# A change to a kernel

A Trainium2 kernel in raw Bass. Each change is traced through the code before it is run; then its result is given, and at the end why.

## The inputs

From the reference program:

~~~python
kernel_name = 'mk_conv_preact_d2_conv_nhwc768_r2_3e757d'
~~~

The reference program's inputs, by name, type and shape:

~~~text
x: float32 [4, 32, 32, 384]
L0_conv_in_proj_w: float32 [384, 384]
L0_conv_conv_w: float32 [192, 1, 3, 3]
L0_conv_conv_b: float32 [192]
L0_conv_x_proj_w: float32 [4, 56, 192]
L0_conv_dt_projs_w: float32 [4, 192, 24]
L0_conv_dt_projs_b: float32 [4, 192]
L0_conv_A_logs: float32 [768, 16]
L0_conv_Ds: float32 [768]
L0_conv_out_norm_g: float32 [192]
L0_conv_out_norm_b: float32 [192]
L0_conv_out_proj_w: float32 [384, 192]
L1_conv_router_w: float32 [4, 384]
L1_conv_router_b: float32 [4]
L1_conv_fc1_w: float32 [4, 96, 384]
L1_conv_fc1_b: float32 [4, 96]
L1_conv_fc2_w: float32 [4, 384, 96]
L1_conv_fc2_b: float32 [4, 384]
~~~

## The kernel

This version passes the check below. Parts that the changes do not touch are left out, as marked.

~~~python
from contextlib import ExitStack
import concourse.bass as bass
from concourse import mybir
F32 = mybir.dt.float32
BF16 = mybir.dt.bfloat16
ALU = mybir.AluOpType
ACT = mybir.ActivationFunctionType
AX_X = mybir.AxisListType.X
P = 128
BATCH = 4
HW = 32
L = HW * HW
C = 384
NC = C // P
GN_GROUPS = 32
DI = 192
HALF = DI - P
N = 16
R = 24
DIRS = 4
KIND = 3
PAIRS = BATCH // 2
TT = L // P
PAD = HW + 2
EXPERTS = 4
HID = 96
BANK = 512
PIECES = 3
PR = 32
KEPT = ("wout", "gam", "bet", "wr", "rb", "w1", "b1", "w2", "b2", "spread", "eyeb", "wdt", "apar", "dpar", "mask", "ones")
PROJ = 4
UNITS = 4 * BATCH
CG = 3
NP = N // 2
STEPS = NP * CG
BLK = 8
RING = 4
CROWS = 3
TRIPLES = 3
LAG = 7
ROUNDS = 3
AHEAD = 2
LN2 = 0.693147
LOG_MAX = 80.0
Y_STORED = 16 * 3 * 4
def need(eng, semaphore, value):
    if isinstance(value, int) and value <= 0:
        return
    eng.wait_ge(semaphore, value)
def neighbours(chunk):
    assert C // GN_GROUPS <= P
    return [c for c in range(NC) if abs(c - chunk) <= 1]
def halves():
    return [slice(q * BANK, (q + 1) * BANK) for q in range(L // BANK)]
def unit_of(u):
    return u // 4, u // 2 % 2, u % 2
def chunks_of(u):
    order = [("Z", ch) for ch in range(4)] + [("BT", 0)]
    if u % 2 == 0:
        order += [("UT", ch) for ch in range(4)]
    return order + [("DUP", i) for i in range(2 * CG)]
CHUNK = {}
# ... lines 63 to 65 left out
def chunk_slot(what, i):
    return {"Z": 0, "BT": 4, "UT": 5, "DUP": 17}[what] + i
def u_load(b, what):
    return 3 * b + ("flat", "turned", "skip").index(what)
def load_rows(sp, d, keep, shared, u):
    b, o, s = unit_of(u)
    rows = keep["rows"]
    sp.dma_start(rows[0:R], d["xd"][b, o, 2 * PR + s * PR:2 * PR + s * PR + R]).then_inc(shared["rows_in"], 16)
    sp.dma_start(rows[PR:PR + N], d["xd"][b, o, s * PR:s * PR + N]).then_inc(shared["rows_in"], 16)
def load_u(sp, d, keep, shared, b, o):
    part = slice(b % 2 * HALF, (b % 2 + 1) * HALF)
    sp.dma_start(keep["u01"][:], d["u"][b // 2, o, b % 2]).then_inc(shared["u_in"], 16)
    for lh, q in enumerate(halves()):
        sp.dma_start(keep["u2"][lh * HALF:(lh + 1) * HALF], d["u"][b // 2, o, 2, part, q]).then_inc(shared["u_in"], 16)
def head(nc, d, keep, keep_from, shared):
    with ExitStack() as ctx:
        def sb(name, shape, dt=F32):
            return ctx.enter_context(nc.sbuf_tensor("h_" + name, shape, dt))
        def sem(name):
            return ctx.enter_context(nc.semaphore("h_" + name))
        eye, gavg = keep["eye"], keep["gavg"]
# ... lines 87 to 92 left out
        xn = sb("xn", [P, 2, NC, L])
# ... lines 94 to 107 left out
        big = [ctx.enter_context(nc.psum_tensor(f"h_big{i}", [P, L], F32)) for i in range(2)]
        pz = [ctx.enter_context(nc.psum_tensor(f"h_pz{i}", [P, BANK], F32)) for i in range(2)]
        pst = ctx.enter_context(nc.psum_tensor("h_pst", [P, BANK], F32))
        weights_in = {name: sem(f"{name}_in") for name in ("eye", "gavg", "win", "conv_p", "wx")}
# ... lines 112 to 121 left out
        xn_ready = sem("xn_ready")
# ... lines 123 to 134 left out
        U_STORED = 16 * 2 * KIND
        block = ctx.enter_context(nc.Block())
        def xd(pair, k):
            return pair * PROJ + k
        def use_t(b, c):
            return b * NC + c if b < 3 else b * NC + c + KIND
        def use_x(pair, kind):
            return 3 * NC + kind if pair == 0 else BATCH * NC + KIND + kind
        def use_p(pair, k):
            return BATCH * NC + PAIRS * KIND + xd(pair, k)
# ... lines 145 to 155 left out
            def store_z(pair):
                sp.wait_ge(z_ready, TT * (pair + 1))
                sp.dma_start(d["sz"][pair], zt[:]).then_inc(z_out, 16)
            def weights(**tiles):
                for name, t in tiles.items():
                    sp.dma_start(t[:], d[name]).then_inc(weights_in[name], 16)
# ... lines 162 to 200 left out
        def _(pe):
            pe.wait_ge(weights_in["eye"], 16)
            def big_for(use):
                if use >= 2:
                    pe.wait_ge(*emptied[use - 2])
                return big[use % 2]
            def transposes(b):
                pe.wait_ge(x_in[b], 16)
                for c in range(NC):
                    buf = big_for(use_t(b, c))
                    for t in range(TT):
                        mm = pe.transpose(buf[:, t * P:(t + 1) * P], xin[b % 2][:, t, c * P:(c + 1) * P], eye[:])
                    mm.then_inc(turned, 1)
            def averages(b, step):
# ... lines 215 to 222 left out
                else:
                    pe.wait_ge(var_stats, b + 1 if b < 2 else BATCH)
                for co in range(NC):
                    near = neighbours(co)
# ... lines 227 to 232 left out
            def in_proj_x(pair):
                pe.wait_ge(xn_ready, 2 * (pair + 1))
                pe.wait_ge(weights_in["win"], 16)
                for kind in range(KIND):
# ... lines 237 to 247 left out
            def in_proj_z(pair, tiles):
                for t in tiles:
                    i = pair * TT + t
                    need(pe, z_ready, i - 1)
                    for b in range(2):
                        for c in range(NC):
                            mm = pe.matmul(pz[i % 2][:, b * DI:(b + 1) * DI], xn[:, b, c, t * P:(t + 1) * P], win[:, c, DI:C],
                                           start=(c == 0), stop=(c == NC - 1))
                    mm.then_inc(z_done, 1)
            def x_proj(pair, tiles):
                for k in tiles:
                    o, b = k // 2, k % 2
                    src = xct if o else xc
                    pe.wait_ge(xct_ready if o else xc_ready, KIND * (pair + 1))
                    pe.wait_ge(weights_in["wx"], 16)
                    buf = big_for(use_p(pair, k))
                    rest_rows = slice(b * HALF, (b + 1) * HALF)
                    for q in halves():
                        pe.matmul(buf[:, q], wx[:, 2 * o], src[:, b, q], start=True, stop=False)
                        mm = pe.matmul(buf[:, q], wx[rest_rows, 2 * o + 1], src[rest_rows, 2, q], start=False, stop=True)
                    mm.then_inc(xd_done, 1)
# ... lines 269 to 291 left out
        def _(act):
            def copy_xt(b):
                for c in range(NC):
                    act.wait_ge(turned, b * NC + c + 1)
                    if b >= 2:
                        act.wait_ge(xt_out[b - 2], 16)
                        act.wait_ge(xn_ready, b - 1)
                    nc.scalar.copy(xt[:, b % 2, c], big[use_t(b, c) % 2][:]).then_inc(xt_ready, 1)
            def root(b):
                act.wait_ge(var_sums, b + 1 if b < 2 else BATCH)
                nc.scalar.activation(std[:, b], pst[:, (b * 2 + 1) * NC:(b * 2 + 2) * NC], ACT.Sqrt,
                                     bias=eps[:]).then_inc(std_ready, 1)
            def fill_xpad(pair, kinds):
                act.wait_ge(borders, 1)
                for kind in kinds:
                    act.wait_ge(xh_done, pair * KIND + kind + 1)
                    need(act, convolved[kind], pair * 9)
                    nc.scalar.copy(xpad[:, kind, 1:HW + 1, 1:HW + 1],
                                   big[use_x(pair, kind) % 2][:].rearrange("p (h w) -> p h w", h=HW)).then_inc(xpad_ready, 1)
            def silu_z(pair, tiles):
                for t in tiles:
                    i = pair * TT + t
                    act.wait_ge(z_done, i + 1)
                    need(act, z_out, 16 * pair)
                    nc.scalar.activation(zt[:, t], pz[i % 2][:, 0:2 * DI], ACT.Silu).then_inc(z_ready, 1)
            def silu_conv(pair, kind):
                act.wait_ge(weights_in["conv_p"], 16)
                act.wait_ge(convolved[kind], (pair + 1) * 9)
                need(act, u_out, U_STORED * pair)
                need(act, xct_ready, KIND * pair)
                need(act, xd_done, PROJ * pair)
                nc.scalar.activation(xc[:, kind], acc[:, kind], ACT.Silu, bias=conv_p[:, kind, 9:10]).then_inc(xc_ready, 1)
            def take_xd(pair, k):
                i = xd(pair, k)
                act.wait_ge(xd_done, i + 1)
                need(act, xd_out[i % 2], 16 * (i // 2))
                nc.scalar.copy(dbl[:, i % 2], big[use_p(pair, k) % 2][:]).then_inc(xd_taken, 1)
            copy_xt(0)
            copy_xt(1)
# ... lines 331 to 371 left out
        def _(dve):
            chain = ctx.enter_context(nc.semaphore("h_chain"))
            links = [0]
            def link(ins):
                links[0] += 1
                ins.then_inc(chain, 1)
                dve.wait_ge(chain, links[0])
            link(nc.vector.memset(eps[:], 1e-5))
            def channel_stats(b):
                for c in range(NC):
                    dve.wait_ge(xt_ready, b * NC + c + 1)
                    for h, q in enumerate(halves()):
                        last = nc.vector.bn_stats(st[:, c, h], xt[:, b % 2, c, q])
                    link(last)
                    last = nc.vector.bn_aggr(mv[:, b, c], st[:, c].rearrange("p a s -> p (a s)"))
                last.then_inc(chan_stats, 1)
            def about_group(b):
                dve.wait_ge(chan_stats, b + 1)
                dve.wait_ge(mean_sums, b + 1)
                link(nc.vector.tensor_copy(gmean[:, b], pst[:, b * 2 * NC:(b * 2 + 1) * NC]))
                link(nc.vector.tensor_tensor(dev[:, b], mv[:, b, :, 0], gmean[:, b], ALU.subtract))
                link(nc.vector.tensor_tensor(dev[:, b], dev[:, b], dev[:, b], ALU.mult))
                nc.vector.tensor_tensor(chan_var[:, b], mv[:, b, :, 1], dev[:, b], ALU.add).then_inc(var_stats, 1)
            def normalise(b):
                dve.wait_ge(std_ready, b + 1)
                link(nc.vector.reciprocal(rstd[:, b], std[:, b]))
                need(dve, z_done, TT * (b // 2))
                for c in range(NC):
                    last = nc.vector.tensor_scalar(xn[:, b % 2, c], xt[:, b % 2, c], gmean[:, b, c:c + 1],
                                                   rstd[:, b, c:c + 1], ALU.subtract, ALU.mult)
                last.then_inc(xn_ready, 1)
            channel_stats(0)
            about_group(0)
# ... lines 405 to 422 left out
        def _(pool):
            nc.gpsimd.memset(xpad[:], 0.0).then_inc(borders, 1)
            for pair in range(PAIRS):
                for kind in range(KIND):
                    pool.wait_ge(xc_ready, pair * KIND + kind + 1)
                    need(pool, u_out, U_STORED * pair)
                    need(pool, xd_done, PROJ * pair)
                    nc.gpsimd.tensor_copy(xct[:, kind].rearrange("p (w h) -> p h w", w=HW),
                                          xc[:, kind].rearrange("p (h w) -> p h w", h=HW)).then_inc(xct_ready, 1)
def scan(nc, d, keep, ys, shared):
    with ExitStack() as ctx:
        def sb(name, shape, dt=F32):
            return ctx.enter_context(nc.sbuf_tensor("s_" + name, shape, dt))
        def sem(name):
            return ctx.enter_context(nc.semaphore("s_" + name))
        eye, mask, rows, u01, u2, wdt = (keep[k] for k in ("eye", "mask", "rows", "u01", "u2", "wdt"))
# ... lines 439 to 454 left out
        pb = ctx.enter_context(nc.psum_tensor("s_pb", [P, 2, L], F32))
        py = ctx.enter_context(nc.psum_tensor("s_py", [P, L], F32))
        py2 = ctx.enter_context(nc.psum_tensor("s_py2", [P, BANK], F32))
        pm = ctx.enter_context(nc.psum_tensor("s_pm", [P, BANK], F32))
# ... lines 459 to 484 left out
        LAST = UNITS * STEPS
        U_LOADED, ROWS_LOADED = 16 * 3, 16 * 2
        def flow(s):
            return slice(None, None, -1) if s else slice(None)
        def tokens(t, blk):
            return t[:, blk::BLK]
        def build_d(eng, tt, u, piece, built):
            eng.wait_ge(chunk_taken, CHUNK[u, "BT", 0] + 1)
            need(eng, b_row, STEPS * (u - 1) + 6 * (piece + 1) if u else 0)
            rows_n = slice(4 * piece, 4 * piece + 4)
            shape = [P, 4 * BLK, HALF]
            tt(dd[:, rows_n].rearrange("p n k j -> p (n k) j"),
               bt[:, u % 2, rows_n].rearrange("p n k -> p (n k)").unsqueeze(2).broadcast_to(shape),
               mask[:].unsqueeze(1).broadcast_to(shape), ALU.mult).then_inc(built, 1)
        def round_cols(r):
            return slice(r * BANK, (r + 1) * BANK)
        def taken(b, o):
            return 2 * b + o
        @block.sync
        def _(sp):
            def load_crow(n):
                u = n // NP
                b, o, s = unit_of(u)
                need(sp, hc_ready, CG * (n - CROWS + 1))
                for par in range(2):
                    row = d["xd"][b, o, s * PR + N + 2 * (n % NP) + par]
                    sp.dma_start(crow[par * HALF:(par + 1) * HALF, n % CROWS], row.partition_broadcast(HALF))\
                      .then_inc(crow_in[n % CROWS], 16)
            def store_y(b, o):
                sp.wait_ge(y_taken, 2 * (taken(b, o) + 1))
                part = slice(b % 2 * HALF, (b % 2 + 1) * HALF)
                sp.dma_start(d["y"][b // 2, o, b % 2], y01[:]).then_inc(y_stored[b // 2], 16)
                for lh, q in enumerate(halves()):
                    sp.dma_start(d["y"][b // 2, o, 2, part, q], y2[lh * HALF:(lh + 1) * HALF]).then_inc(y_stored[b // 2], 16)
# ... lines 519 to 544 left out
        def _(pe):
# ... lines 546 to 574 left out
            def spread_b(u, i):
# ... lines 576 to 579 left out
                if i % 6 == 0:
                    piece = i // 6
                    pe.wait_ge(d_pool if piece % 2 else d_act, 2 * u + piece // 2 + 1)
                need(pe, h_ready, step - 1)
                for blk in range(BLK):
# ... lines 585 to 623 left out
        def _(act):
            def take_chunk(u, what, i):
# ... lines 626 to 638 left out
                if what == "DUP":
                    g, r = i // 2, i % 2
                    dst, src = dup[:, u % 2, g, r * BANK:(r + 1) * BANK], pm[:]
                nc.scalar.copy(dst, src).then_inc(chunk_taken, 1)
            def exponent(u, part):
                if part == 0:
                    act.wait_ge(chunk_taken, CHUNK[u, "Z", 3] + 1)
                    nc.scalar.activation(ez, zs, ACT.Abs).then_inc(abs_ready, 1)
                if part == 1:
                    act.wait_ge(abs_ready, u + 1)
                    nc.scalar.activation(ez, ez, ACT.Exp, scale=-1.0).then_inc(exp_ready, 1)
                if part == 2:
                    act.wait_ge(exp_ready, u + 1)
                    nc.scalar.activation(wz, ez, ACT.Identity, bias=1.0).then_inc(w_ready, 1)
            def logarithm(u, r):
                act.wait_ge(exp_ready, u + 1)
                act.wait_ge(chunk_taken, CHUNK[u, "DUP", 0])
                need(act, dt_ready, ROUNDS * u + r)
                nc.scalar.activation(pm[:], ez[:, round_cols(r)], ACT.Ln, bias=1.0).then_inc(ln_ready, 1)
            def build_rows(u, piece, lo, hi):
                if lo == 0:
                    act.wait_ge(chunk_taken, CHUNK[u, "BT", 0] + 1)
                    need(act, b_row, STEPS * (u - 1) + 6 * (piece + 1) if u else 0)
                for at in range(lo, min(hi, 4 * BLK)):
                    n, blk = 4 * piece + at // BLK, at % BLK
                    row = nc.scalar.activation(dd[:, n, blk], mask[:], ACT.Identity, scale=bt[:, u % 2, n, blk:blk + 1])
                if hi >= 4 * BLK:
                    row.then_inc(d_act, 1)
            def share(k):
                return 4 * BLK * k // 12
            def decay(step):
                u, i = step // STEPS, step % STEPS
                n, g = i // CG, i % CG
                b, o, s = unit_of(u)
                if n == 0:
                    act.wait_ge(chunk_taken, CHUNK[u, "DUP", 2 * g + 1] + 1)
                need(act, h_ready, step - RING + 1)
                col = ((o + 2 * s) * CG + g) * NP + n
                nc.scalar.activation(a[:, step % RING], dup[:, u % 2, g], ACT.Exp, scale=aneg[:, col:col + 1]).then_inc(a_ready, 1)
            def take_y(b):
                act.wait_ge(y_added, CG * NP * 4 * (b + 1))
                act.wait_ge(y_stored[b // 2], Y_STORED // 4 * (2 * (b % 2) + 1))
                nc.scalar.copy(y01[:], py[:]).then_inc(y_taken, 1)
                nc.scalar.copy(y2[:], py2[:]).then_inc(y_taken, 1)
            act.preload_act_table_set("natural_log_exp_and_others")
            act.wait_ge(amin_ready, 1)
# ... lines 685 to 724 left out
        def _(dve):
            def softplus(u, r, part):
                at = round_cols(r)
                count = ROUNDS * u + r + 1
                if part == 0:
                    dve.wait_ge(w_ready, u + 1)
                    dve.wait_ge(ln_ready, count)
                    nc.vector.scalar_tensor_tensor(pm[:], wz[:, at], -1.0, pm[:], ALU.add, ALU.subtract).then_inc(short_ready, 1)
                if part == 1:
                    dve.wait_ge(short_ready, count)
                    nc.vector.tensor_tensor(pm[:], ez[:, at], pm[:], ALU.subtract).then_inc(log_ready, 1)
                if part == 2:
                    dve.wait_ge(log_ready, count)
                    nc.vector.scalar_tensor_tensor(pm[:], ez[:, at], LN2, pm[:], ALU.mult, ALU.max).then_inc(floor_ready, 1)
                if part == 3:
                    dve.wait_ge(floor_ready, count)
                    nc.vector.scalar_tensor_tensor(zs[:, at], zs[:, at], 0.0, pm[:], ALU.max, ALU.add).then_inc(dt_ready, 1)
            def times_u(u):
                dve.wait_ge(dt_ready, ROUNDS * (u + 1))
                dve.wait_ge(chunk_taken, CHUNK[u - u % 2, "UT", 3] + 1)
                need(dve, b_row, STEPS * (u - 1))
                nc.vector.tensor_tensor(dtut[:, u % 2].rearrange("p k c -> p (k c)"), zs, ut[:].rearrange("p k c -> p (k c)"),
                                        ALU.mult).then_inc(dtu_ready, 1)
            def take_y(b):
                dve.wait_ge(y_added, CG * NP * (4 * b + 2))
                dve.wait_ge(u_in, U_LOADED * (u_load(b, "skip") + 1))
                if b:
                    dve.wait_ge(y_stored[(b - 1) // 2], Y_STORED // 4 * (2 * ((b - 1) % 2) + 2))
                nc.vector.scalar_tensor_tensor(y01[:], u01[:], dsum[:, 0:1], py[:], ALU.mult, ALU.add).then_inc(y_taken, 1)
                nc.vector.scalar_tensor_tensor(y2[:], u2[:], dsum[:, 1:2], py2[:], ALU.mult, ALU.add).then_inc(y_taken, 1)
            def step_h(step):
                s, n, g = step // STEPS % 2, step // CG, step % CG
                dve.wait_ge(b_row, step + 1)
                dve.wait_ge(a_ready, step + 1)
                need(dve, y_added, CG * (n - TRIPLES) + (2 if g < 2 else 3))
                f = flow(s)
                nc.vector.tensor_tensor_scan(h[:, step % (TRIPLES * CG), f], a[:, step % RING, f], pb[:, step % 2, f], 0.0,
                                             ALU.mult, ALU.add).then_inc(h_ready, 1)
# ... lines 763 to 784 left out
        def _(pool):
            def times_c(step):
                n = step // CG
                at = step % (TRIPLES * CG)
                if step % CG == 0:
                    pool.wait_ge(crow_in[n % CROWS], 32 * (n // CROWS + 1))
                pool.wait_ge(h_ready, step + 1)
                nc.gpsimd.tensor_tensor(h[:, at], h[:, at], crow[:, n % CROWS], ALU.mult).then_inc(hc_ready, 1)
            pool.wait_ge(shared["kept_in"], 16 * len(KEPT))
            build_d(pool, nc.gpsimd.tensor_tensor, 0, 1, d_pool)
# ... lines 795 to 801 left out
def add_orientations(eng, tt, ys, shared, pair):
    for kind in range(KIND):
        eng.wait_ge(shared["y0_in"], 16 * (pair + 1))
        eng.wait_ge(shared["y1_in"], 16 * (pair + 1))
        whole = ys["y0"][:, kind].rearrange("p (h w) -> p h w", h=HW)
        tt(whole, whole, ys["y1"][:, kind].rearrange("p (w h) -> p h w", w=HW), ALU.add).then_inc(shared["sum_ready"], 1)
def tail(nc, d, keep, ys, shared):
    with ExitStack() as ctx:
        def sb(name, shape, dt=F32):
            return ctx.enter_context(nc.sbuf_tensor("t_" + name, shape, dt))
        def sem(name):
            return ctx.enter_context(nc.semaphore("t_" + name))
        eye, gavg, wout, gam, bet, wr, rb, w1, b1, w2, b2, spread, eyeb = (
            keep[k] for k in ("eye", "gavg", "wout", "gam", "bet", "wr", "rb", "w1", "b1", "w2", "b2", "spread", "eyeb"))
        y0, y1 = ys["y0"], ys["y1"]
        yt = sb("yt", [P, TT, 2, DI])
# ... lines 818 to 833 left out
        x1 = sb("x1", [P, 2, NC, L])
        xn = sb("xn", [P, 2, NC, L])
        pr = sb("pr", [P, TT, EXPERTS])
        ex = sb("ex", [P, TT, EXPERTS])
        ge = sb("ge", [P, TT, EXPERTS])
        rank = sb("rank", [P, TT, EXPERTS])
        comb = sb("comb", [P, TT, EXPERTS])
        left = sb("left", [P, TT, EXPERTS])
        red = sb("red", [P, TT])
        parts = sb("parts", [P, TT, PIECES, PR], BF16)
        combt = sb("combt", [PIECES * PR, L], BF16)
        b2_hi = sb("b2_hi", [PIECES * PR, C], BF16)
        b2_mid = sb("b2_mid", [PIECES * PR, C], BF16)
        b2_rest = sb("b2_rest", [PIECES * PR, C])
        b2_parts = sb("b2_parts", [PIECES * PR, C], BF16)
        out = sb("out", [P, 4, C])
        big = [ctx.enter_context(nc.psum_tensor(f"t_big{i}", [P, L], F32)) for i in range(2)]
        small = [ctx.enter_context(nc.psum_tensor(f"t_small{i}", [P, BANK], F32)) for i in range(3)]
        stat = ctx.enter_context(nc.psum_tensor("t_stat", [P, BANK], F32))
        y0_in, y1_in, sum_ready = shared["y0_in"], shared["y1_in"], shared["sum_ready"]
        sz_in = sem("sz_in")
        xt_in = [sem(f"xt_in{b}") for b in range(BATCH)]
        yt_done = sem("yt_done")
        small_taken = sem("small_taken")
        ln_stat = sem("ln_stat")
        ln_std = sem("ln_std")
        yln = sem("yln")
        gate_ready = sem("gate_ready")
        back_done = sem("back_done")
        yg_ready = sem("yg_ready")
        op_done = sem("op_done")
        x1_ready = sem("x1_ready")
        stats = sem("stats")
        sums = sem("sums")
        std_ready = sem("std_ready")
        xn_ready = sem("xn_ready")
        lg_done = sem("lg_done")
        lg_ready = sem("lg_ready")
        ex_ready = sem("ex_ready")
        comb_ready = sem("comb_ready")
        ct_done = sem("ct_done")
        f1_done = sem("f1_done")
        gelu_ready = sem("gelu_ready")
        sp_done = sem("sp_done")
        hw_ready = sem("hw_ready")
        f2_done = sem("f2_done")
        b2_ready = sem("b2_ready")
        out_stored = [sem(f"out_stored{i}") for i in range(4)]
        block = ctx.enter_context(nc.Block())
        def stage(b):
            nxt = b + 1 < BATCH
            steps = [("F1", b, 1)]
            steps += [("STA", b + 1)] if nxt else []
            steps += [("CT", b)]
            steps += [("STB", b + 1)] if nxt else []
            steps += [("F1", b, 2), ("SP", b, 0), ("SP", b, 1), ("SP", b, 2)]
            steps += [("LG", b + 1), ("F1", b + 1, 0)] if nxt else []
            steps += [("F2", b, t) for t in range(TT)]
            steps += [("BK", 1, k) for k in range(KIND)] if b == 0 else []
            steps += [("OP", b + 2, c) for c in range(NC)] if b + 2 < BATCH else []
            return steps
        order = [("YT", 0, t) for t in range(TT)] + [("BK", 0, k) for k in range(KIND)]
        order += [("OP", 0, c) for c in range(NC)]
        order += [("OP", 1, 0), ("STA", 0), ("OP", 1, 1), ("STB", 0), ("OP", 1, 2)]
        order += [("YT", 1, t) for t in range(TT)]
        order += [("LG", 0), ("F1", 0, 0)]
        for b in range(BATCH):
            order += stage(b)
        large = [s for s in order if s[0] in ("BK", "OP", "F1", "SP")]
        little = [s for s in order if s[0] in ("YT", "CT", "F2")]
        def big_of(*step):
            return big[large.index(step) % 2]
        def small_of(*step):
            return small[little.index(step) % 3]
        def emptied(step):
            kind, b, i = step
            return {"BK": (yg_ready, b * KIND + i + 1), "OP": (x1_ready, b * NC + i + 1),
                    "F1": (gelu_ready, b * NC + i + 1), "SP": (hw_ready, b * NC + i + 1)}[kind]
        @block.sync
        def _(sp):
            sp.dma_start(sz[:].rearrange("p t b c -> p t (b c)"), d["sz"][0]).then_inc(sz_in, 16)
            sp.dma_start(xt[0], d["xt"][0].rearrange("c p l -> p c l")).then_inc(xt_in[0], 16)
            sp.wait_ge(shared["y_stored"][1], Y_STORED)
            sp.wait_ge(yt_done, TT)
            sp.dma_start(y0[:], d["y"][1, 0].rearrange("t p l -> p t l")).then_inc(y0_in, 16)
# ... lines 919 to 922 left out
            for b in range(BATCH):
                for t in range(TT):
                    i = b * TT + t
                    sp.wait_ge(small_taken, little.index(("F2", b, t)) + 1)
                    sp.dma_start(d["out"][b, t * P:(t + 1) * P, :], out[:, i % 4]).then_inc(out_stored[i % 4], 16)
                    if t == 0 and b + 2 < BATCH:
# ... lines 929 to 933 left out
        def _(pe):
            def y_to_tokens(pair, t):
                if t == 0:
                    pe.wait_ge(sum_ready, KIND * (pair + 1))
                for kind in range(KIND):
                    mm = pe.transpose(small_of("YT", pair, t)[:, kind * P:(kind + 1) * P], y0[:, kind, t * P:(t + 1) * P], eye[:])
                mm.then_inc(yt_done, 1)
            def gated_back(pair, kind):
                for t in range(TT):
                    if kind == 0:
                        pe.wait_ge(gate_ready, pair * TT + t + 1)
                    mm = pe.transpose(big_of("BK", pair, kind)[:, t * P:(t + 1) * P], gated[:, t, kind], eye[:])
                mm.then_inc(back_done, 1)
            def out_proj(b, c):
                pair, o = b // 2, b % 2
                r = slice(o * HALF, (o + 1) * HALF)
                pe.wait_ge(yg_ready, KIND * (pair + 1))
                for q in halves():
                    buf = big_of("OP", b, c)[:, q]
                    pe.matmul(buf, wout[:, 0, c * P:(c + 1) * P], yg[:, o, q], start=True, stop=False)
                    mm = pe.matmul(buf, wout[r, 1, c * P:(c + 1) * P], yg[r, 2, q], start=False, stop=True)
                mm.then_inc(op_done, 1)
            def average(b, step):
                pe.wait_ge(stats, 2 * b + step + 1)
                need(pe, lg_ready, b)
                for co in range(NC):
                    near = neighbours(co)
                    for ci in near:
                        rhs = mv[:, ci, 0:1] if step == 0 else chan_var[:, ci:ci + 1]
                        col = step * NC + co
                        mm = pe.matmul(stat[:, col:col + 1], gavg[:, ci * NC + co], rhs,
                                       start=(ci == near[0]), stop=(ci == near[-1]))
                mm.then_inc(sums, 1)
            def logits(b):
                pe.wait_ge(xn_ready, b + 1)
                for t in range(TT):
                    for c in range(NC):
                        mm = pe.matmul(stat[:, 64 + t * EXPERTS:64 + (t + 1) * EXPERTS], xn[:, b % 2, c, t * P:(t + 1) * P], wr[:, c],
                                       start=(c == 0), stop=(c == NC - 1))
                mm.then_inc(lg_done, 1)
            def first_layer(b, j):
                for q in halves():
                    for c in range(NC):
                        mm = pe.matmul(big_of("F1", b, j)[:, q], w1[:, c, j * P:(j + 1) * P], xn[:, b % 2, c, q],
                                       start=(c == 0), stop=(c == NC - 1))
                mm.then_inc(f1_done, 1)
            def turn_weights(b):
                pe.wait_ge(comb_ready, b + 1)
                buf = small_of("CT", b)[:].bitcast(BF16)
                for t in range(TT):
                    mm = pe.transpose(buf[0:PIECES * PR, t * P:(t + 1) * P], parts[:, t].rearrange("p a r -> p (a r)"), eyeb[:])
                mm.then_inc(ct_done, 1)
            def spread_weights(b, j):
                pe.wait_ge(small_taken, little.index(("CT", b)) + 1)
                for q in halves():
                    mm = pe.matmul(big_of("SP", b, j)[:, q], spread[:, j * P:(j + 1) * P], combt[0:PR, q], start=True, stop=True)
                mm.then_inc(sp_done, 1)
            def second_layer(b, t):
                if t == 0:
                    pe.wait_ge(hw_ready, NC * (b + 1))
                    pe.wait_ge(b2_ready, 5)
                tok = slice(t * P, (t + 1) * P)
                ps = small_of("F2", b, t)[:, 0:C]
                pe.matmul(ps, combt[:, tok], b2_parts[:], start=True, stop=False, skip_group_check=True)
                for j in range(NC):
                    pe.matmul(ps, hid[:, j, tok], w2[:, j], start=False, stop=False, skip_group_check=True)
                for c in range(NC):
                    mm = pe.matmul(ps[:, c * P:(c + 1) * P], x1[:, b % 2, c, tok], eye[:], start=False, stop=(c == NC - 1),
                                   skip_group_check=True)
                mm.then_inc(f2_done, 1)
            work = {"YT": y_to_tokens, "BK": gated_back, "OP": out_proj, "STA": lambda b: average(b, 0),
                    "STB": lambda b: average(b, 1), "LG": logits, "F1": first_layer, "CT": turn_weights,
                    "SP": spread_weights, "F2": second_layer}
            for step in order:
                if step in large and large.index(step) >= 2:
                    pe.wait_ge(*emptied(large[large.index(step) - 2]))
                if step in little and little.index(step) >= 3:
                    pe.wait_ge(small_taken, little.index(step) - 2)
                work[step[0]](*step[1:])
        @block.scalar
        def _(act):
            def take_yt(pair):
                for t in range(TT):
                    act.wait_ge(yt_done, pair * TT + t + 1)
                    need(act, gate_ready, TT * pair)
                    src = small_of("YT", pair, t)
                    nc.scalar.copy(yt[:, t, :, 0:P], src[:, 0:2 * P].rearrange("p (b c) -> p b c", b=2))
                    nc.scalar.copy(yt[:, t, :, P:DI], src[:, 2 * P:3 * P].rearrange("p (b c) -> p b c", b=2)).then_inc(small_taken, 1)
            def root_ln(pair):
                act.wait_ge(ln_stat, pair + 1)
                nc.scalar.activation(ln_r[:], ln_mv[:, :, :, 1], ACT.Sqrt, bias=eps[:]).then_inc(ln_std, 1)
            def take_back(pair):
                need(act, op_done, 2 * NC * pair)
                for kind in range(KIND):
                    act.wait_ge(back_done, pair * KIND + kind + 1)
                    nc.scalar.copy(yg[:, kind], big_of("BK", pair, kind)[:]).then_inc(yg_ready, 1)
            def root(b):
                act.wait_ge(sums, 2 * b + 2)
                nc.scalar.activation(std[:], stat[:, NC:2 * NC], ACT.Sqrt, bias=eps[:]).then_inc(std_ready, 1)
            def exp_logits(b):
                act.wait_ge(lg_ready, b + 1)
                nc.scalar.activation(ex[:], pr[:], ACT.Exp).then_inc(ex_ready, 1)
            def gelu(b, j):
                act.wait_ge(f1_done, NC * b + j + 1)
                if j == 0:
                    need(act, f2_done, TT * b)
                    act.wait_ge(x1_ready, 2 * NC)
                nc.scalar.activation(hid[:, j], big_of("F1", b, j)[:], ACT.Gelu, bias=b1[:, j:j + 1]).then_inc(gelu_ready, 1)
            def take_weights(b):
                act.wait_ge(ct_done, b + 1)
                nc.scalar.copy(combt[:], small_of("CT", b)[0:PIECES * PR].bitcast(BF16)).then_inc(small_taken, 1)
            def take_out(b, tiles):
                for t in tiles:
                    i = b * TT + t
                    act.wait_ge(f2_done, i + 1)
                    need(act, out_stored[i % 4], 16 * (i // 4))
                    nc.scalar.copy(out[:, i % 4], small_of("F2", b, t)[:, 0:C]).then_inc(small_taken, 1)
            take_yt(0)
            root_ln(0)
            take_back(0)
            root(0)
            take_yt(1)
            exp_logits(0)
            gelu(0, 0)
            for b in range(BATCH):
                nxt = b + 1 < BATCH
                gelu(b, 1)
                take_weights(b)
                if nxt:
                    root(b + 1)
                gelu(b, 2)
                take_out(b, range(3))
                if b == 0:
                    root_ln(1)
                take_out(b, range(3, 6))
                if nxt:
                    exp_logits(b + 1)
                take_out(b, range(6, TT))
                if nxt:
                    gelu(b + 1, 0)
                if b == 0:
                    take_back(1)
        @block.gpsimd
        def _(pool):
            def gate(pair):
                pool.wait_ge(sz_in, 16 * (pair + 1))
                need(pool, back_done, KIND * pair)
                for t in range(TT):
                    pool.wait_ge(yln, pair * TT + t + 1)
                    nc.gpsimd.tensor_tensor(gated[:, t, 0:2], yt[:, t, :, 0:P], sz[:, t, :, 0:P], ALU.mult)
                    nc.gpsimd.tensor_tensor(gated[:, t, 2].rearrange("p (b c) -> p b c", b=2), yt[:, t, :, P:DI], sz[:, t, :, P:DI],
                                            ALU.mult).then_inc(gate_ready, 1)
            gate(0)
            add_orientations(pool, nc.gpsimd.tensor_tensor, ys, shared, 1)
            gate(1)
        @block.vector
        def _(dve):
            chain = ctx.enter_context(nc.semaphore("t_chain"))
            links = [0]
            def link(ins):
                links[0] += 1
                ins.then_inc(chain, 1)
                dve.wait_ge(chain, links[0])
            V = nc.vector
            def ln_stats(pair):
                for t in range(TT):
                    dve.wait_ge(small_taken, little.index(("YT", pair, t)) + 1)
                    for b in range(2):
                        last = V.bn_stats(ln_st[:, t, b], yt[:, t, b])
                link(last)
                for t in range(TT):
                    for b in range(2):
                        last = V.bn_aggr(ln_mv[:, t, b], ln_st[:, t, b])
                last.then_inc(ln_stat, 1)
# ... lines 1108 to 1122 left out
            def residual(b, c):
                dve.wait_ge(xt_in[b], 16)
                need(dve, f2_done, TT * (b - 1))
                dve.wait_ge(op_done, NC * b + c + 1)
                V.tensor_tensor(x1[:, b % 2, c], xt[b == 1][:, c], big_of("OP", b, c)[:], ALU.add).then_inc(x1_ready, 1)
                dve.wait_ge(x1_ready, NC * b + c + 1)
                for h, q in enumerate(halves()):
                    last = V.bn_stats(st[:, c, h], x1[:, b % 2, c, q])
                link(last)
                last = V.bn_aggr(mv[:, c], st[:, c].rearrange("p a s -> p (a s)"))
                if c == NC - 1:
                    last.then_inc(stats, 1)
            def group_means(b):
                dve.wait_ge(stats, 2 * b + 1)
                dve.wait_ge(sums, 2 * b + 1)
                link(V.tensor_copy(gmean[:], stat[:, 0:NC]))
                link(V.tensor_tensor(dev[:], mv[:, :, 0], gmean[:], ALU.subtract))
                link(V.tensor_tensor(dev[:], dev[:], dev[:], ALU.mult))
                V.tensor_tensor(chan_var[:], mv[:, :, 1], dev[:], ALU.add).then_inc(stats, 1)
            def normalise(b):
                dve.wait_ge(std_ready, b + 1)
                link(V.reciprocal(rstd[:], std[:]))
                need(dve, f1_done, NC * (b - 1))
                for c in range(NC):
                    last = V.tensor_scalar(xn[:, b % 2, c], x1[:, b % 2, c], gmean[:, c:c + 1], rstd[:, c:c + 1], ALU.subtract, ALU.mult)
                last.then_inc(xn_ready, 1)
            def route(b):
                def wide(x):
                    return x.unsqueeze(2).broadcast_to([P, TT, EXPERTS])
                dve.wait_ge(lg_done, b + 1)
                lg = stat[:, 64:64 + TT * EXPERTS].rearrange("p (t e) -> p t e", e=EXPERTS)
                link(V.tensor_tensor(pr[:], lg, rb[:].unsqueeze(1).broadcast_to([P, TT, EXPERTS]), ALU.add))
                link(V.tensor_reduce(red[:], pr[:], AX_X, ALU.max))
                V.tensor_tensor(pr[:], pr[:], wide(red[:]), ALU.subtract).then_inc(lg_ready, 1)
# ... lines 1157 to 1160 left out
                link(V.memset(rank[:], 0.0))
                for gap in range(1, EXPERTS):
                    m = EXPERTS - gap
                    link(V.tensor_tensor(ge[:, :, 0:m], pr[:, :, 0:m], pr[:, :, gap:EXPERTS], ALU.is_ge))
                    link(V.tensor_tensor(rank[:, :, gap:EXPERTS], rank[:, :, gap:EXPERTS], ge[:, :, 0:m], ALU.add))
                    link(V.tensor_tensor(rank[:, :, 0:m], rank[:, :, 0:m], ge[:, :, 0:m], ALU.subtract))
                    link(V.tensor_scalar(rank[:, :, 0:m], rank[:, :, 0:m], 1.0, None, ALU.add))
# ... lines 1168 to 1173 left out
                need(dve, ct_done, b)
                E4 = EXPERTS
                link(V.tensor_copy(parts[:, :, 0, 0:E4], comb[:]))
                link(V.tensor_tensor(left[:], comb[:], parts[:, :, 0, 0:E4], ALU.subtract))
# ... lines 1178 to 1181 left out
            def weigh(b, j):
                dve.wait_ge(gelu_ready, NC * b + j + 1)
                dve.wait_ge(sp_done, NC * b + j + 1)
                V.tensor_tensor(hid[:, j], hid[:, j], big_of("SP", b, j)[:], ALU.mult).then_inc(hw_ready, 1)
            def split_b2():
                V.tensor_copy(b2_hi[:], b2[:]).then_inc(b2_ready, 1)
                dve.wait_ge(b2_ready, 1)
                V.tensor_tensor(b2_rest[:], b2[:], b2_hi[:], ALU.subtract).then_inc(b2_ready, 1)
                dve.wait_ge(b2_ready, 2)
                V.tensor_copy(b2_mid[:], b2_rest[:]).then_inc(b2_ready, 1)
                dve.wait_ge(b2_ready, 3)
                V.tensor_tensor(b2_parts[:], b2_rest[:], b2_mid[:], ALU.subtract).then_inc(b2_ready, 1)
                dve.wait_ge(b2_ready, 4)
                V.tensor_copy(b2_parts[0:PR], b2_hi[0:PR])
                V.tensor_copy(b2_parts[PR:2 * PR], b2_mid[PR:2 * PR]).then_inc(b2_ready, 1)
            link(V.memset(eps[:], 1e-5))
            ln_stats(0)
# ... lines 1199 to 1223 left out
def kept(nc, ctx, d):
    def sb(name, shape, dt=F32):
        return ctx.enter_context(nc.sbuf_tensor("k_" + name, shape, dt))
    keep = dict(
        eye=sb("eye", [P, P]), eyeb=sb("eyeb", [P, P], BF16), gavg=sb("gavg", [P, NC * NC, P]),
        wout=sb("wout", [P, 2, C]),
        gam=sb("gam", [P, DI]), bet=sb("bet", [P, DI]), wr=sb("wr", [P, NC, EXPERTS]), rb=sb("rb", [P, EXPERTS]),
        w1=sb("w1", [P, NC, C]), b1=sb("b1", [P, NC]), w2=sb("w2", [P, NC, C]), b2=sb("b2", [PIECES * PR, C]),
        spread=sb("spread", [PR, C], BF16),
    )
    keep["area"] = sb("area", [P, BLK, L])
    keep["rows"] = sb("rows", [2 * PR, L])
    keep["ones"] = keep["rows"][R:R + 1]
    keep["u01"] = sb("u01", [P, L])
    keep["u2"] = sb("u2", [P, BANK])
    keep["wdt"] = sb("wdt", [R + 1, DIRS, DI])
    keep["apar"] = sb("apar", [P, DIRS * STEPS])
    keep["dpar"] = sb("dpar", [P, 2, DIRS])
    keep["mask"] = sb("mask", [P, HALF])
    from_dram = dict(wout=d["wout"], gam=d["ln_g"].partition_broadcast(P), bet=d["ln_b"].partition_broadcast(P), wr=d["wr"],
                     rb=d["rb"].partition_broadcast(P), w1=d["w1"], b1=d["b1"], w2=d["w2"], b2=d["b2"], spread=d["spread"],
                     eyeb=d["eyeb"], wdt=d["wdt"], apar=d["apar"], dpar=d["dpar"], mask=d["mask"], ones=d["ones"])
    return keep, from_dram
def bass_vision_mamba_moe(nc, x, eye, win, wx, gavg, conv_p, ones, wdt, apar, dpar, mask, wout, ln_g, ln_b, wr, rb, w1, b1, w2, b2, spread, eyeb, out):
    def scratch(name, shape, dt=F32):
        return nc.dram_tensor("scratch_" + name, shape, dt, kind="Internal").ap()
    d = dict(
        x=x.rearrange("b h w c -> b (h w) c"), eye=eye, win=win, wx=wx, gavg=gavg, conv_p=conv_p, ones=ones, wdt=wdt,
        apar=apar, dpar=dpar, mask=mask, wout=wout, ln_g=ln_g, ln_b=ln_b, wr=wr, rb=rb, w1=w1, b1=b1, w2=w2, b2=b2, spread=spread, eyeb=eyeb,
        out=out.rearrange("b h w c -> b (h w) c"),
# ... lines 1254 to 1256 left out
    with ExitStack() as ctx:
        keep, keep_from = kept(nc, ctx, d)
        def sem(name):
            return ctx.enter_context(nc.semaphore(name))
# ... lines 1261 to 1267 left out
        def sb(name, shape):
            return ctx.enter_context(nc.sbuf_tensor("y_" + name, shape, F32))
# ... lines 1270 to 1272 left out
def lay_out(np, a):
# ... lines 1274 to 1279 left out
    def by_kind(w):
        w = np.moveaxis(w, -1, 0)
        return np.stack([w[0:P], w[0:P], np.concatenate([w[P:], w[P:]])])
# ... lines 1283 to 1288 left out
        for rows in (slice(0, HALF), slice(HALF, P)):
# ... lines 1290 to 1316 left out
    b2[:, 0:PIECES * EXPERTS] = np.tile(a["L1_conv_fc2_b"], (PIECES, 1))
# ... lines 1318 to 1320 left out
    spread[0:PIECES * EXPERTS] = np.tile(np.arange(EXPERTS)[:, None] == e[None, :], (PIECES, 1))
# ... lines 1322 to 1324 left out
_INS = ["x", "eye", "win", "wx", "gavg", "conv_p", "ones", "wdt", "apar", "dpar", "mask", "wout", "ln_g", "ln_b", "wr", "rb", "w1", "b1", "w2",
        "b2", "spread", "eyeb"]
def kernel(**inputs):
# ... lines 1328 to 1336 left out
    for name in _INS:
        a = _np.ascontiguousarray(laid[name])
        arrays[f"in_{name}_dram"] = a
        args.append(nc.dram_tensor(f"in_{name}_dram", a.shape, _mybir.dt.from_np(a.dtype), kind="ExternalInput").ap())
    args.append(nc.dram_tensor("out_0_dram", (BATCH, HW, HW, C), F32, kind="ExternalOutput").ap())
# ... lines 1342 to 1345 left out
~~~

## The check

Each version is built for the chip and then run in the instruction-level simulator with its race detector on. The run must end, and the outputs must be finite and agree with the reference within bounds. A version can fail by a data race, a semaphore race, a deadlock, NaN or inf, wrong values, a read of memory that it has not written, or a refusal by the build. The simulator fills memory that was never written with NaN and refuses most reads of bytes that still belong to an earlier tile.

## Change 1, to the kernel above

~~~diff
--- before.py
+++ after.py
@@ -847,6 +847,7 @@
         b2_rest = sb("b2_rest", [PIECES * PR, C])
         b2_parts = sb("b2_parts", [PIECES * PR, C], BF16)
         out = sb("out", [P, 4, C])
+        lrow = keep["rows"][0:PR + EXPERTS, 0:BANK]
         big = [ctx.enter_context(nc.psum_tensor(f"t_big{i}", [P, L], F32)) for i in range(2)]
         small = [ctx.enter_context(nc.psum_tensor(f"t_small{i}", [P, BANK], F32)) for i in range(3)]
         stat = ctx.enter_context(nc.psum_tensor("t_stat", [P, BANK], F32))
@@ -867,6 +868,7 @@
         sums = sem("sums")
         std_ready = sem("std_ready")
         xn_ready = sem("xn_ready")
+        lr_done = sem("lr_done")
         lg_done = sem("lg_done")
         lg_ready = sem("lg_ready")
         ex_ready = sem("ex_ready")
@@ -887,7 +889,7 @@
             steps += [("CT", b)]
             steps += [("STB", b + 1)] if nxt else []
             steps += [("F1", b, 2), ("SP", b, 0), ("SP", b, 1), ("SP", b, 2)]
-            steps += [("LG", b + 1), ("F1", b + 1, 0)] if nxt else []
+            steps += [("LR", b + 1), ("F1", b + 1, 0), ("LG", b + 1)] if nxt else []
             steps += [("F2", b, t) for t in range(TT)]
             steps += [("BK", 1, k) for k in range(KIND)] if b == 0 else []
             steps += [("OP", b + 2, c) for c in range(NC)] if b + 2 < BATCH else []
@@ -896,11 +898,11 @@
         order += [("OP", 0, c) for c in range(NC)]
         order += [("OP", 1, 0), ("STA", 0), ("OP", 1, 1), ("STB", 0), ("OP", 1, 2)]
         order += [("YT", 1, t) for t in range(TT)]
-        order += [("LG", 0), ("F1", 0, 0)]
+        order += [("LR", 0), ("F1", 0, 0), ("LG", 0)]
         for b in range(BATCH):
             order += stage(b)
         large = [s for s in order if s[0] in ("BK", "OP", "F1", "SP")]
-        little = [s for s in order if s[0] in ("YT", "CT", "F2")]
+        little = [s for s in order if s[0] in ("YT", "CT", "F2", "LR")]
         def big_of(*step):
             return big[large.index(step) % 2]
         def small_of(*step):
@@ -964,12 +966,20 @@
                         mm = pe.matmul(stat[:, col:col + 1], gavg[:, ci * NC + co], rhs,
                                        start=(ci == near[0]), stop=(ci == near[-1]))
                 mm.then_inc(sums, 1)
+            def logit_rows(b):
+                pe.wait_ge(xn_ready, b + 1)
+                buf = small_of("LR", b)
+                for c in range(NC):
+                    for k, q in enumerate(halves()):
+                        mm = pe.matmul(buf[k * PR:k * PR + EXPERTS], wr[:, c], xn[:, b % 2, c, q], start=(c == 0), stop=(c == NC - 1))
+                mm.then_inc(lr_done, 1)
             def logits(b):
-                pe.wait_ge(xn_ready, b + 1)
+                pe.wait_ge(small_taken, little.index(("LR", b)) + 1)
                 for t in range(TT):
-                    for c in range(NC):
-                        mm = pe.matmul(stat[:, 64 + t * EXPERTS:64 + (t + 1) * EXPERTS], xn[:, b % 2, c, t * P:(t + 1) * P], wr[:, c],
-                                       start=(c == 0), stop=(c == NC - 1))
+                    k, at = t // (TT // 2), t % (TT // 2) * P
+                    mine = slice(k * PR, k * PR + EXPERTS)
+                    mm = pe.matmul(stat[:, 64 + t * EXPERTS:64 + (t + 1) * EXPERTS], lrow[mine, at:at + P], eye[mine, mine],
+                                   start=True, stop=True)
                 mm.then_inc(lg_done, 1)
             def first_layer(b, j):
                 for q in halves():
@@ -1002,7 +1012,7 @@
                                    skip_group_check=True)
                 mm.then_inc(f2_done, 1)
             work = {"YT": y_to_tokens, "BK": gated_back, "OP": out_proj, "STA": lambda b: average(b, 0),
-                    "STB": lambda b: average(b, 1), "LG": logits, "F1": first_layer, "CT": turn_weights,
+                    "STB": lambda b: average(b, 1), "LR": logit_rows, "LG": logits, "F1": first_layer, "CT": turn_weights,
                     "SP": spread_weights, "F2": second_layer}
             for step in order:
                 if step in large and large.index(step) >= 2:
@@ -1030,6 +1040,12 @@
             def root(b):
                 act.wait_ge(sums, 2 * b + 2)
                 nc.scalar.activation(std[:], stat[:, NC:2 * NC], ACT.Sqrt, bias=eps[:]).then_inc(std_ready, 1)
+            def take_rows(b):
+                act.wait_ge(lr_done, b + 1)
+                need(act, lg_done, b)
+                buf = small_of("LR", b)
+                nc.scalar.copy(lrow[0:EXPERTS], buf[0:EXPERTS])
+                nc.scalar.copy(lrow[PR:PR + EXPERTS], buf[PR:PR + EXPERTS]).then_inc(small_taken, 1)
             def exp_logits(b):
                 act.wait_ge(lg_ready, b + 1)
                 nc.scalar.activation(ex[:], pr[:], ACT.Exp).then_inc(ex_ready, 1)
@@ -1053,6 +1069,7 @@
             take_back(0)
             root(0)
             take_yt(1)
+            take_rows(0)
             exp_logits(0)
             gelu(0, 0)
             for b in range(BATCH):
@@ -1062,6 +1079,8 @@
                 if nxt:
                     root(b + 1)
                 gelu(b, 2)
+                if nxt:
+                    take_rows(b + 1)
                 take_out(b, range(3))
                 if b == 0:
                     root_ln(1)
~~~

### Trace

1. The diff, hunk by hunk.
- H1: `lrow = keep["rows"][0:PR + EXPERTS, 0:BANK]`, an fp32 view [36, 512] of the kept SBUF tensor `rows` [64, 1024].
- H2: new semaphore `lr_done`.
- H3: `stage`: LR(b+1), F1(b+1,0), LG(b+1) replace LG(b+1), F1(b+1,0).
- H4: the same order in the prologue; "LR" joins `little`, which shifts slots in `small[0..2]` and the `small_taken` values.
- H5: `logit_rows` writes `small_of("LR", b)`; `logits` now waits on `small_taken`, reads `lrow` and `eye`, writes `stat[:, 64:96]`; its `xn_ready` wait moves to `logit_rows`.
- H6: `work["LR"]`.
- H7: `take_rows` on ScalarE, two copies from PSUM to `lrow`.
- H8, H9: calls `take_rows(0)` and `take_rows(b + 1)`.

2. `little` indices. YT0: 0-7, YT1: 8-15, LR0: 16, CT0: 17, LR1: 18, F2(0): 19-26, CT1: 27, LR2: 28, F2(1): 29-36, CT2: 37, LR3: 38, F2(2): 39-46, CT3: 47, F2(3): 48-55. ScalarE raises `small_taken` in the order take_yt(0), take_yt(1), take_rows(0), take_weights(0), take_rows(1), take_out(0) x8, take_weights(1), take_rows(2), and so on; b=3 has no take_rows. The sequences match, one increment per step, all from one engine, so count i+1 means step i is taken. The printed waits use `little.index`.

3. Slot reuse. LR0 uses small[1] and waits `small_taken >= 14` (index 13, small[1]). LR1: small[0], waits 16 (index 15). LR2: small[1], waits 26 (index 25). LR3: small[2], waits 36 (index 35). The next writers CT or F2 wait `index - 2` as well: F2(0,0), index 19, small[1], waits 17, which is take_rows(0). That increment sits on the second copy only; the first copy is earlier on the same engine, and the Trainium skill, "PSUM — Partial Sum Buffer", states the ScalarE queue is strict FIFO. Reuse is closed.

4. Accumulation in `logit_rows`. Order: c0k0 (start, partitions 0-3), c0k1 (start, partitions 32-35), c1k0, c1k1, c2k0, c2k1. Does the second start clear the first group's bits? The same PSUM page limits the cleared region to the bank on the 32-partition quadrants written, and calls groups in different quadrants independent. k=0 is quadrant 0, k=1 is quadrant 1. Output [4, 512] fp32 is one bank; `wr[:, c]` is [128, 4], the moving operand [128, 512]; both use all 128 rows, so these are column tiles, not row tiles. Values are logits[e, token] for each half.

5. `lrow` contents. `take_rows` waits `lr_done >= b+1`, raised on the last matmul, and writes rows 0-3 and 32-35, the only rows read. The overwrite waits `lg_done >= b`. Row 24 (`ones`) is untouched. The scan's last use of `rows` lies in an earlier block; the joining lines are left out. `eye[32:36, 32:36]` is an identity. Token index: t=0 gives k=0, at=0; t=5 gives k=1, at=128, tokens 640-767; t=7 gives at=384, tokens 896-1023. All correct.

6. `stat` against its readers. LG(b+1) overwrites columns 64-95 read by route(b). `average(b+1, ·)` earlier on TensorE waits `lg_ready >= b+1`, raised after the read. `root(b+1)` and `group_means(b+1)` read the same bank before `xn_ready` reaches b+2, which LR(b+1) waits for. STA(b+2) waits `lg_ready >= b+2`. No engine pair meets on this bank.

7. `xn` and the lost wait. F1(b+1,0) relied on the `xn_ready` wait in `logits`; LR now stands before it and carries that wait. normalise(b+2) waits `f1_done >= 3(b+1)`, F1(b,2), which is issued after LR(b); matmuls complete in order by the Trainium skill, "TensorE: Matmul & The Clock Gate".

8. Deadlock, prologue. TensorE: LR0, F1(0,0), LG0. F1(0,0) waits for OP(1,1) to be emptied, `x1_ready >= 5`, from residual(1,1); earlier this wait came after LG0. The VectorE order is in left-out lines 1199-1223, so whether residual(1,1) precedes route(0) is not shown. LG0 waits 17; take_rows(0) needs only LR0. `exp_logits(0)` then `gelu(0,0)` follow.

9. Deadlock, stages. LR(b+1), then F1(b+1,0) waits for SP(b,1) emptied, `hw_ready >= 3b+2`, from weigh(b,1). LG(b+1) now depends on it, so weigh(b,1) must precede route(b+1) on VectorE. In the passing ScalarE order `take_out(b, range(3))` precedes `exp_logits(b + 1)` and needs F2(b,0), which needs `hw_ready >= 3(b+1)`; so all weighs precede the part of route that needs `ex_ready`. Where the first part of route stands is left out. take_rows(b+1) follows gelu(b,2), whose F1(b,2) precedes LR(b+1); normalise(b+1) needs root(b+1), earlier on ScalarE. The printed lines form no cycle.

10. The new `logits` matmuls. Trips t=0..3 read `lrow[0:4]`, `eye[0:4, 0:4]`; trips t=4..7 read `lrow[32:36]`, `eye[32:36, 32:36]`. The TensorE page says the row tile position follows the operands' start partition: rows 0 for t=0..3, rows 32 for t=4..7, contraction 4 each. All eight write `stat`, one PSUM bank, on partitions 0-127: t=3 columns 76-79, t=4 columns 80-83. Is there a wait between t=3 and t=4? The loop has none; the only wait is before the loop, the only increment `mm.then_inc(lg_done, 1)` after it.

11. The PSUM page of step 3 states that different row tiles may not access one bank at the same time, that software must synchronise them, and that two such writes into one bank and quadrant raise the collision error at four or more fp32 columns per matmul. Here both are 32-row tiles, each writes four columns, and all four quadrants are shared. In-order completion (step 7) does not help: matmuls in distinct row groups run concurrently, starting a few ns apart. The row-sliced matmuls in `out_proj` differ: within one call each pairs with a full 128-row matmul, not with a disjoint row tile, and between calls TensorE waits on `x1_ready` before an `out_proj` buffer is reused. So t=3 and t=4 are unordered writes to one bank.

12. Space: no new SBUF or PSUM allocation, one more semaphore. All new operands are fp32; ScalarE reads PSUM at partitions 0 and 32.

13. Weighing. Counts, slots, values and written bytes close (steps 2-7). A deadlock is possible only through unseen VectorE order and is not shown. The row-tile pair in `logits` is present on every schedule, first at LG0, t=3 to t=4, and again in each batch. The forecast is a PSUM bank conflict on `stat`, reported as a data race.

Verdict before the run: it fails with a data race (chance of passing: 35 in 100).

### Result

The version failed with a data race.

~~~text
PsumBankConflict: PSUM bank conflict (core 0): PE WRITE(t_stat) and the earlier PE WRITE(t_stat) both use PSUM bank 7, partitions 0-31, and nothing orders them: the earlier instruction is PE instruction #15494 and engine PE is only synchronized with PE instructions through #15484. PSUM collision: two Tensor Engine matmuls from different row tiles (stationary operands at SBUF partitions 0 and 32, tiling mode 32x128) write the same PSUM bank quadrant (partitions 0-127 and 0-127) without ordering. The PE array runs different row tiles of one tiling mode concurrently; on trn2 this is NRT error 1004 (PSUM_COLLISION) at 4 or more fp32 columns per matmul and silently wrong sums at 1-2 columns.
Prior Instruction I-23913 :  PE Matmult out=[dt.float32@t_stat_set+76:[[512, 128], [1, 4]]] in=[dt.float32@k_eye_set:[[128, 4], [1, 4]], dt.float32@k_rows_set+384:[[1024, 4], [1, 128]]] start_tensor_calc=True stop_tensor_calc=True tile_size=(32, 128) tile_position=(0, 0) 
Current Instruction I-23914 :  PE Matmult out=[dt.float32@t_stat_set+80:[[512, 128], [1, 4]]] in=[dt.float32@k_eye_set+4128:[[128, 4], [1, 4]], dt.float32@k_rows_set+32768:[[1024, 4], [1, 128]]] start_tensor_calc=True stop_tensor_calc=True tile_size=(32, 128) tile_position=(32, 0) 
~~~

## Trying a fix

Steps 10 and 11 found it: I-23913 writes `t_stat` column 76 at row tile (0, 0), I-23914 column 80 at (32, 0), both in bank 7. A repair must make the t=4 matmul wait for the completion of t=3.

~~~diff
--- before.py
+++ after.py
@@ -870,4 +870,5 @@
         xn_ready = sem("xn_ready")
         lr_done = sem("lr_done")
+        lg_half = sem("lg_half")
         lg_done = sem("lg_done")
         lg_ready = sem("lg_ready")
@@ -981,4 +982,7 @@
                     mm = pe.matmul(stat[:, 64 + t * EXPERTS:64 + (t + 1) * EXPERTS], lrow[mine, at:at + P], eye[mine, mine],
                                    start=True, stop=True)
+                    if t == TT // 2 - 1:
+                        mm.then_inc(lg_half, 1)
+                        pe.wait_ge(lg_half, b + 1)
                 mm.then_inc(lg_done, 1)
             def first_layer(b, j):
~~~

The fourth matmul raises `lg_half` on completion, and TensorE waits for it before t=4, so the two row tiles no longer overlap. The next batch starts behind `take_rows`, which waits for `lg_done`. The count is one per batch and `lg_done` keeps its values. One more semaphore is used. A deadlock in later stages, through VectorE lines not printed, could still show, but `exp_logits` already comes behind the weighs, so a pass is likely. Chance of passing: 88 in 100.

The patched version passed the check.

The patch cures the fault: `pe.wait_ge(lg_half, b + 1)` orders the pair once per batch. The pass confirms this in the simulator; the patched version was not run on a chip. "A repair must make the t=4 matmul wait" is too strong: keeping both halves of `lrow` on partitions 0-3 would also remove the second row tile.

## Why change 1 failed

The rule that decides is the one from the Trainium skill, "PSUM — Partial Sum Buffer": different row tiles may not use one bank at the same time, and software must synchronise them. Before the change `logits` contracted over all 128 rows, so it had no row tiles and queue order was enough. A chip would meet the fault too: the page reports error 1004 for such writes at four or more fp32 columns, and each matmul here writes four.

The trace in hindsight. The forecast was right, and steps 10 and 11 decided it. Steps 5, 8 and 9 rested on left-out lines: the join between scan and tail, and the VectorE order of residual, route and weigh. The patched version adds only the `lg_half` lines, so in the simulator it settles those doubts: no deadlock and no race on `rows`. It also keeps the two interleaved accumulation groups of step 4 in one bank.

To carry over. When a change makes matmuls take short operands that lie in different row tiles, such as those that start at partitions 0 and 32, check whether they write the same PSUM bank and quadrant. If they do, and both have one tiling mode, look for a wait on the earlier matmul's completion before the later one, direct or through another engine, or an explicit drain between them, since issue order on TensorE does not separate row tiles of one tiling mode.
